# A change to a kernel

A Trainium2 kernel in Tile for eight cores. Each change is traced through the code before it is run; then its result is given, and at the end why.

## The inputs

From the reference program:

~~~python
kernel_name = 'mk_adaln_d1_jaxref_r4_25defa'
_drawn_inputs = setup_float32
def setup_float32(seed: int=0):
    np.random.seed(seed)
    _w = jnp.asarray
    def _L0_attn_setup():
        import jax, jax.numpy as jnp
        import numpy as np
        B, S, D = (2, 512, 256)
        H = 16
        HD = D // H
        WINDOW = 128
        SCALE = HD ** (-0.5)
        def _local_mask(seq_len):
            idx = jnp.arange(seq_len)
            band = jnp.abs(idx[:, None] - idx[None, :]) <= WINDOW // 2
            return jnp.where(band, 0.0, -jnp.inf).astype(jnp.float32)
        key = jax.random.key(0)
        ks = jax.random.split(key, 5)
        x = jax.random.normal(ks[0], (B, S, D), dtype=jnp.float32)
        w_qkv = jax.random.normal(ks[1], (D, 3 * D), dtype=jnp.float32) * D ** (-0.5)
        b_qkv = jax.random.normal(ks[2], (3 * D,), dtype=jnp.float32) * 0.02
        w_out = jax.random.normal(ks[3], (D, D), dtype=jnp.float32) * D ** (-0.5)
        b_out = jax.random.normal(ks[4], (D,), dtype=jnp.float32) * 0.02
        return {'x': x, 'w_qkv': w_qkv, 'b_qkv': b_qkv, 'w_out': w_out, 'b_out': b_out}
    _L0_attn_in = _L0_attn_setup()
    def _L0_ffn_setup():
        import jax, jax.numpy as jnp
        import numpy as np
        B, S, H, I = (2, 512, 256, 128)
        E, K, G, TG = (64, 8, 8, 4)
        SCALE = 2.5
        CAP = 256
        key = jax.random.key(0)
        ks = jax.random.split(key, 6)
        hidden_states = jax.random.normal(ks[0], (B, S, H), jnp.float32)
        gate_w = jax.random.normal(ks[1], (E, H), jnp.float32) * 0.02
        gate_bias = jax.random.normal(ks[2], (E,), jnp.float32) * 0.02
        w_gate = jax.random.normal(ks[3], (E, H, I), jnp.float32) * (1.0 / np.sqrt(H))
        w_up = jax.random.normal(ks[4], (E, H, I), jnp.float32) * (1.0 / np.sqrt(H))
        w_down = jax.random.normal(ks[5], (E, I, H), jnp.float32) * (1.0 / np.sqrt(I))
        return {'hidden_states': hidden_states, 'gate_w': gate_w, 'gate_bias': gate_bias, 'w_gate': w_gate, 'w_up': w_up, 'w_down': w_down}
    _L0_ffn_in = _L0_ffn_setup()
    _L0_c = _w((lambda *s: np.random.randn(*s).astype(np.float32) * 0.05)(8, 256))
    _L0_wmod = _w((lambda *s: np.random.randn(*s).astype(np.float32) * 0.05)(256, 6 * 256) * 256 ** (-0.5))
    _d = {'L0_attn_x': _L0_attn_in['x'], 'L0_attn_w_qkv': _L0_attn_in['w_qkv'], 'L0_attn_b_qkv': _L0_attn_in['b_qkv'], 'L0_attn_w_out': _L0_attn_in['w_out'], 'L0_attn_b_out': _L0_attn_in['b_out'], 'L0_ffn_gate_w': _L0_ffn_in['gate_w'], 'L0_ffn_gate_bias': _L0_ffn_in['gate_bias'], 'L0_ffn_w_gate': _L0_ffn_in['w_gate'], 'L0_ffn_w_up': _L0_ffn_in['w_up'], 'L0_ffn_w_down': _L0_ffn_in['w_down'], 'L0_c': _L0_c, 'L0_wmod': _L0_wmod}
    _x0 = _d['L0_attn_x']
    _d['L0_attn_x'] = jax.random.normal(jax.random.fold_in(jax.random.key(0), 1), (8, 512, 256), dtype=_x0.dtype)
    del _x0
    return _d
def setup_float32(seed=0):
    import zlib
    import numpy as np
    out = dict(_drawn_inputs(seed))
    spreads = {}
    factors = {'L0_attn_b_qkv': 4.962, 'L0_attn_b_out': 5.555}
    for name, (base, spread) in spreads.items():
        noise = np.random.default_rng([zlib.crc32(name.encode()), seed]).standard_normal(out[name].shape)
        drawn = base * np.exp(spread * noise) if base else spread * noise
        out[name] = jnp.asarray(drawn.astype(out[name].dtype))
    for name, factor in factors.items():
        out[name] = (out[name] * factor).astype(out[name].dtype)
    return out
def setup_inputs():
    return {k: jnp.asarray(v).astype(jnp.bfloat16) for k, v in setup_float32(0).items()}
~~~

## The kernel

This version passes the check below. Parts that the changes do not touch are left out, as marked.

~~~python
from concourse import mybir
import concourse.bass as bass
import numpy as np
import ml_dtypes
from concourse.kernels.custom_comms.mesh import tile_mesh_allgather_device, tile_mesh_alltoall_device
A = mybir.AluOpType
F = mybir.ActivationFunctionType
AX = mybir.AxisListType
BF = mybir.dt.bfloat16
# ... lines 10 to 15 stand in the diff
def input_shard_spec():
    return {
        "L0_attn_x": (SH, None, None),
        "L0_c": (SH, None),
        "L0_ffn_w_gate": (SH, None, None),
        "L0_ffn_w_up": (SH, None, None),
        "L0_ffn_w_down": (SH, None, None),
    }
def _tables():
    p = np.arange(128)
    ident = np.eye(128, dtype=np.float32)
    big = 3.3e38
# ... lines 28 to 34 stand in the diff
    e_of, hi = p // 16, p % 16
    R = ((e_of[:, None, None] == np.arange(8)[None, :, None]) & ((hi // 8)[:, None, None] == np.arange(2)[None, None, :])).reshape(128, 16)
    lm = np.repeat((hi % 8)[:, None] == np.arange(8)[None, :], 16, axis=1)
    th = np.concatenate([stri, ones, iota, R, lm], 1).astype(np.float16)
    par = (p // 16) % 2
    dum = np.broadcast_to((2048 + 128 * np.arange(2)[None, None, :] + p[:, None, None]), (128, 8, 2)).reshape(128, 16)
    tf = np.concatenate([(par == 0)[:, None], (par == 1)[:, None], dum], 1).astype(np.float32)
    sel = (np.arange(8)[None, :, None] < np.arange(8)[:, None, None]) * np.ones((8, 8, 128))
    sel = sel.astype(np.float16)
    tid = np.zeros((8, 128, 4), np.float32)
    for c in range(8):
        tid[c] = 512 * c + 4 * p[:, None] + np.arange(4)[None, :] - 2048
    return tb, th, tf, sel, tid
def kernel(tc, ins, outs):
    nc = tc.nc
    V, S, T, P = nc.vector, nc.scalar, nc.tensor, nc.gpsimd
    x_in, c_in, wmod_in = ins["L0_attn_x"], ins["L0_c"], ins["L0_wmod"]
    out = outs[0]
    tb, th, tf, sel, tid = _tables()
    tb_d = nc.inline_tensor(tb, "tab_b")
    th_d = nc.inline_tensor(th, "tab_h")
    tf_d = nc.inline_tensor(tf, "tab_f")
    sel_d = nc.inline_tensor(sel, "tab_sel")
    tid_d = nc.inline_tensor(tid, "tab_tid")
    h2_d = nc.dram_tensor("h2_d", [512, 256], BF)
    hall = nc.dram_tensor("hall", [4096, 256], BF)
    part = nc.dram_tensor("part", [4352, 256], BF)
    pid = nc.partition_id()
    with tc.sbuf_pool(name="sb", bufs=1) as sb, tc.sbuf_pool(name="wk", bufs=3) as wk, tc.sbuf_pool(name="w1", bufs=1) as w1, tc.psum_pool(name="ps", bufs=2) as ps:
        x = sb.tile([128, 4, 256], BF, name="x")
# ... lines 65 to 79 stand in the diff
        nc.sync.dma_start(out=bo0[:], in_=ins["L0_attn_b_out"][:].unsqueeze(0))
        gw = sb.tile([64, 256], BF, name="gw")
        nc.sync.dma_start(out=gw[:], in_=ins["L0_ffn_gate_w"][:, :])
        gbias = sb.tile([1, 64], BF, name="gbias")
        nc.sync.dma_start(out=gbias[:], in_=ins["L0_ffn_gate_bias"][:].unsqueeze(0))
        TH = sb.tile([128, 416], F16, name="TH")
        nc.sync.dma_start(out=TH[:], in_=th_d[:])
        stri, oneh, iota16, RT, LM = TH[:, 0:128], TH[:, 128:256], TH[:, 256:272], TH[:, 272:288], TH[:, 288:416]
        TF = sb.tile([128, 18], F32, name="TF")
        nc.sync.dma_start(out=TF[:], in_=tf_d[:])
        SELT = sb.tile([8, 128], F16, name="SELT")
        nc.sync.dma_start(out=SELT[:], in_=sel_d[bass.ds(pid, 1), :, :].rearrange("a r m -> (a r) m"))
# ... lines 92 to 105 stand in the diff
        one1 = oneb[0:1, 0:1]
        cps = ps.tile([128, 2], F32, tag="m")
        for k in range(2):
            T.matmul(cps[:, k:k + 1], lhsT=crow[0:1, 128 * k:128 * k + 128], rhs=one1, start=True, stop=True)
        ce = sb.tile([128, 2], F32, name="ce")
        S.activation(ce[:], cps[:], F.Exp, scale=-1.0)
        V.tensor_scalar(out=ce[:], in0=ce[:], scalar1=1.0, scalar2=None, op0=A.add)
        V.reciprocal(ce[:], ce[:])
        sc = sb.tile([128, 2], BF, name="sc")
        V.tensor_tensor(sc[:], ce[:], cps[:], A.mult)
        scb = sb.tile([128, 2, 128], BF, name="scb")
        V.tensor_copy(out=scb[:], in_=sc[:].unsqueeze(2).to_broadcast([128, 2, 128]))
        mcol = ps.tile([128, 4], F32, tag="m")
        for b in range(4):
            for k in range(2):
                T.matmul(mcol[:, b:b + 1], lhsT=wmod[:, k, 128 * b:128 * b + 128], rhs=sc[:, k:k + 1], start=(k == 0), stop=(k == 1))
# ... lines 122 to 183 stand in the diff
        def proj_v():
            for c in range(5):
                pv = ps.tile([128, 272], F32, tag="m")
                for k in range(2):
                    T.matmul(pv[:], lhsT=hT[:, k, 128 * c:128 * c + 128], rhs=wvp[:, k, :, :].rearrange("p h d -> p (h d)"), start=(k == 0), stop=False)
                T.matmul(pv[:], lhsT=orow[0:1, 128 * c:128 * c + 128], rhs=bvp[:].rearrange("p h d -> p (h d)"), start=False, stop=True)
# ... lines 190 to 226 stand in the diff
        V.tensor_scalar(out=f1[:], in0=sflat, scalar1=1e26, scalar2=None, op0=A.is_lt)
        V.scalar_tensor_tensor(f2[:], sflat, 1e-26, f1[:], A.is_gt, A.mult)
        fm = wk.tile([128, 1], F32, tag="fm")
        V.tensor_reduce(fm[:], f2[:], AX.X, A.min)
        fb = wk.tile([128, 1], BF, tag="fb")
        V.tensor_scalar(out=fb[:], in0=fm[:], scalar1=-1.0, scalar2=1.0, op0=A.mult, op1=A.add)
        fps = ps.tile([1, 1], F32, tag="m")
# ... lines 234 to 248 stand in the diff
                        P.affine_select(out=sk[:], in_=sk[:], pattern=[[-1, 256]], compare_op=A.is_ge, fill=-3.0e38, base=128, channel_multiplier=1)
                        if t == 0:
                            V.memset(sk[:, 0:64], -3.0e38)
                        if t == 3:
                            V.memset(sk[:, 192:256], -3.0e38)
                        mr = wk.tile([128, 1], F32, tag="mr")
                        V.tensor_reduce(mr[:], sk[:], AX.X, A.max)
# ... lines 256 to 332 stand in the diff
        S.activation(score[:], score[:], F.Exp, scale=-1.0)
        sfc = sb.tile([128, 4, 64], F32, name="sfc")
        V.tensor_tensor(sfc[:], score[:], gbs[:].unsqueeze(1).to_broadcast([128, 4, 64]), A.add)
        s8 = sfc[:].rearrange("p t (g e) -> p (t g) e", e=8)
        M1 = w1.tile([128, 32, 4], F32, tag="M1")
        N1 = w1.tile([128, 32, 4], F32, tag="N1")
        V.tensor_tensor(M1[:], s8[:, :, 0:4], s8[:, :, 4:8], A.max)
        V.tensor_tensor(N1[:], s8[:, :, 0:4], s8[:, :, 4:8], A.min)
        cur, nxt = M1, N1
        for w in (2, 1):
            M2 = w1.tile([128, 32, w], F32, tag=f"M2{w}")
            X2 = w1.tile([128, 32, w], F32, tag=f"X2{w}")
            Y2 = w1.tile([128, 32, w], F32, tag=f"Y2{w}")
# ... lines 346 to 351 left out
        P.memset(gs[:, :, 8:12], 1e30)
        V.tensor_tensor(gs[:, :, 0:8], cur[:].rearrange("p (t g) o -> p t (g o)", g=8), nxt[:].rearrange("p (t g) o -> p t (g o)", g=8), A.add)
        gm = w1.tile([128, 4, 8], F32, tag="gm")
        gr = w1.tile([128, 4, 12], F32, tag="gr")
# ... lines 356 to 358 left out
        pen = w1.tile([128, 4, 8], F32, tag="pen")
        V.tensor_scalar(out=pen[:], in0=gr[:, :, 0:8], scalar1=-1e29, scalar2=-1e30, op0=A.is_gt, op1=A.mult)
        tmp = sb.tile([128, 4, 64], F32, name="tmp")
        V.tensor_tensor(tmp[:].rearrange("p t (g e) -> p t g e", e=8), sfc[:].rearrange("p t (g e) -> p t g e", e=8), pen[:].unsqueeze(3).to_broadcast([128, 4, 8, 8]), A.add)
        rep = sb.tile([128, 4, 64], F32, name="rep")
        em = w1.tile([128, 4, 8], F32, tag="em")
# ... lines 365 to 367 left out
        mask = sb.tile([128, 4, 64], F16, name="mask")
        V.tensor_scalar(out=mask[:], in0=rep[:], scalar1=-2e30, scalar2=None, op0=A.is_lt)
        cnt = ps.tile([1, 64], F32, tag="m")
        for t in range(4):
            T.matmul(cnt[:], lhsT=oneh[:, 0:1], rhs=mask[:, t, :], start=(t == 0), stop=(t == 3))
        cnts = sb.tile([1, 64], F16, name="cnts")
        V.tensor_copy(out=cnts[:], in_=cnt[:])
        call = sb.tile([8, 64], F16, name="call")
        tile_mesh_allgather_device(tc, call[:], cnts[:], "R p f -> S (R p) f", replica_groups=G, stream="cnt")
        wraw = sb.tile([128, 4, 64], F32, name="wraw")
        wsum = w1.tile([128, 4], F32, tag="wsum")
        V.tensor_tensor(wraw[:], score[:], mask[:], A.mult)
        V.tensor_reduce(wsum[:], wraw[:], AX.X, A.add)
        V.tensor_scalar(out=wsum[:], in0=wsum[:], scalar1=1e-20, scalar2=None, op0=A.add)
        V.reciprocal(wsum[:], wsum[:])
        V.tensor_scalar(out=wsum[:], in0=wsum[:], scalar1=2.5, scalar2=None, op0=A.mult)
        wts = sb.tile([128, 4, 64], F16, name="wts")
# ... lines 385 to 420 stand in the diff
        V.scalar_tensor_tensor(snd[:], inv[:, :, :, 1, :], TF[:, 1:2], snd0[:], A.mult, A.add)
        rcv = sb.tile([128, 8, 32], F32, name="rcv")
        tile_mesh_alltoall_device(tc, rcv[:], snd[:].rearrange("p g v l -> p g (v l)"), replica_groups=G, pattern="R p S f -> S p R f", stream="cnt")
        ml = w1.tile([128, 2, 16], F32, tag="ml")
        V.tensor_reduce(ml[:].rearrange("p v l -> p (v l)"), rcv[:].rearrange("p r f -> p f r"), AX.X, A.add)
        xl = w1.tile([128, 2, 8, 16], F16, tag="xl")
        for v in range(2):
            V.tensor_tensor(xl[:, v], ml[:, v, :].unsqueeze(1).to_broadcast([128, 8, 16]), LM.rearrange("p (h l) -> p h l", l=16), A.mult)
        lp = ps.tile([128, 2, 16], F32, tag="m")
        for v in range(2):
            T.matmul(lp[:, v, :], lhsT=xl[:, v].rearrange("p h l -> p (h l)"), rhs=RT, start=True, stop=True)
        wsl = sb.tile([128, 16], F32, name="wsl")
        V.tensor_copy(out=wsl[:], in_=lp[:, 1, :])
        t2_ = w1.tile([128, 16], F32, tag="t2_")
        t3_ = w1.tile([128, 16], F32, tag="t3_")
        V.scalar_tensor_tensor(t2_[:], wsl[:], 0.0, lp[:, 0, :], A.is_gt, A.mult)
        V.scalar_tensor_tensor(t3_[:], wsl[:], 0.0, TF[:, 2:18], A.is_le, A.mult)
        gix = sb.tile([128, 16], U32, name="gix")
        six = sb.tile([128, 16], U32, name="six")
        V.tensor_scalar(out=gix[:], in0=t2_[:], scalar1=2048.0, scalar2=None, op0=A.add)
        V.scalar_tensor_tensor(six[:], t2_[:], 2048.0, t3_[:], A.add, A.add)
        LOOK = 3
        xgs = {}
        def gather(e):
            xg = wk.tile([128, 2, 256], BF, tag="xg", bufs=4)
            for hf in range(2):
                j = 2 * e + hf
                P.indirect_dma_start(out=xg[:, hf, :], out_offset=None, in_=hall[:], in_offset=bass.IndirectOffsetOnAxis(ap=gix[:, j:j + 1], axis=0))
# ... lines 449 to 451 left out
        for e in range(8):
            xg = xgs[e]
            tpx = ps.tile([128, 2, 256], BF, tag="m")
            for hf in range(2):
                xv = xg[:, hf, :].rearrange("p (d k) -> p k d", k=2)
                for k in range(2):
                    T.transpose(tpx[:, k, 128 * hf:128 * hf + 128], xv[:, k, :], ident)
            xT = wk.tile([128, 2, 256], BF, tag="xT")
            V.tensor_copy(out=xT[:], in_=tpx[:])
            gu = ps.tile([128, 2, 256], F32, tag="s")
            for j, w_ in enumerate((wg, wu)):
                for k in range(2):
                    T.matmul(gu[:, j, :], lhsT=w_[:, e, 128 * k:128 * k + 128], rhs=xT[:, k, :], start=(k == 0), stop=(k == 1))
            sg = wk.tile([128, 256], BF, tag="sg")
            S.activation(sg[:], gu[:, 0, :], F.Silu)
            ac = wk.tile([128, 256], BF, tag="ac")
            V.tensor_tensor(ac[:], sg[:], gu[:, 1, :], A.mult)
            yp = ps.tile([128, 2, 256], F32, tag="o")
            ys = wk.tile([128, 2, 256], BF, tag="ys")
            for hf in range(2):
                T.matmul(yp[:, hf, :], lhsT=ac[:, 128 * hf:128 * hf + 128], rhs=wd[:, e, :], start=True, stop=True)
                j = 2 * e + hf
                if hf == 0:
                    V.tensor_scalar(out=ys[:, hf, :], in0=yp[:, hf, :], scalar1=wsl[:, j:j + 1], scalar2=None, op0=A.mult)
                else:
                    S.activation(ys[:, hf, :], yp[:, hf, :], F.Copy, scale=wsl[:, j:j + 1])
            if e + LOOK < 8:
# ... lines 479 to 485 stand in the diff
        for u in range(2):
            fp = ps.tile([128, 512], F32, tag="m")
            for r in range(8):
                T.matmul(fp[:], lhsT=ident, rhs=ra[:, r, 512 * u:512 * u + 512], start=(r == 0), stop=(r == 7))
            ft = w1.tile([128, 512], F32, tag="ft")
            V.tensor_tensor(ft[:].rearrange("p (i d) -> p i d", i=2), fp[:].rearrange("p (i d) -> p i d", i=2), gbb[:].unsqueeze(1).to_broadcast([128, 2, 256]), A.mult)
            V.tensor_tensor(fin[:, 512 * u:512 * u + 512], ft[:], x1[:, 2 * u:2 * u + 2, :].rearrange("p i d -> p (i d)"), A.add)
        every = sb.tile([128, 8, 1024], BF, name="every")
        tile_mesh_allgather_device(tc, every[:], fin[:], "R p f -> S p R f", replica_groups=G)
# ... lines 495 to 497 left out
~~~

## The check

Each version is built for the chip and then run in the instruction-level simulator with its race detector on. The run must end, and the outputs must be finite and agree with the reference within bounds. A version can fail by a data race, a semaphore race, a deadlock, NaN or inf, wrong values, a read of memory that it has not written, or a refusal by the build. The simulator fills memory that was never written with NaN and refuses most reads of bytes that still belong to an earlier tile. Tile gives a tile its slot at its first write; tiles of one tag take their slots in the order in which the code first writes them, while other ready work may be reordered; a deadlock over slots is found when the kernel is built. The race detector takes semaphore waits and drains, with what follows from them, as order. Queue order serves between TensorE's matmuls and transposes, except in the row-tile case below; on another engine it does not order a compute instruction's write after an earlier compute instruction's read, whatever the distance. It also counts as data races, when nothing orders them, two engines on one PSUM bank and 32-partition quadrant, reads included; two matmuls from different row tiles of one tiling mode into one bank and quadrant; and two Pool instructions in which different Q7 cores both read or both write the same 16 partitions, the cores being counted from each operand's start partition. A wait on an engine's compute instruction covers its earlier compute instructions. Most reads of SBUF or PSUM bytes last written under another tensor's name are refused, padding included.

## Change 1, to the kernel above

~~~diff
--- before.py
+++ after.py
@@ -10,6 +10,7 @@
 F16 = mybir.dt.float16
 F32 = mybir.dt.float32
 I32 = mybir.dt.int32
+I16 = mybir.dt.int16
 U32 = mybir.dt.uint32
 G = [list(range(8))]
 SH = ("core_a", "core_b", "hbm")
@@ -28,7 +29,7 @@
     kp, qf = p[:, None], p[None, :]
     k1 = np.where(kp <= qf, big, 0.0)
     k0 = np.where(kp >= qf, big, 0.0)
-    tb = np.concatenate([ident, k1, k0, np.ones((128, 128))], 1).astype(ml_dtypes.bfloat16)
+    tb = np.concatenate([ident, k1, k0, np.ones((128, 128)), k1 > 0, k0 > 0], 1).astype(ml_dtypes.bfloat16)
     stri = (p[:, None] < p[None, :]).astype(np.float32)
     ones = np.ones((128, 128))
     iota = np.broadcast_to(np.arange(16), (128, 16))
@@ -65,15 +66,18 @@
         nc.sync.dma_start(out=x[:], in_=x_in.rearrange("b (t p) d -> p (b t) d", p=128))
         crow = sb.tile([1, 256], BF, name="crow")
         nc.scalar.dma_start(out=crow[:], in_=c_in[:, :])
-        TB = sb.tile([128, 512], BF, name="TB")
-        nc.scalar.dma_start(out=TB[:], in_=tb_d[:])
-        ident, msk, oneb = TB[:, 0:128], TB[:, 128:384], TB[:, 384:512]
+        wmod = sb.tile([128, 2, 512], BF, name="wmod")
+        wmr = sb.tile([128, 2, 1024], BF, name="wmr")
+        wmv = wmod_in.rearrange("(k p) n -> p k n", p=128)
+        nc.scalar.dma_start(out=wmod[:], in_=wmv[:, :, 0:512])
+        TB = sb.tile([128, 768], BF, name="TB")
+        nc.sync.dma_start(out=TB[:], in_=tb_d[:])
+        ident, msk, oneb, msk01 = TB[:, 0:128], TB[:, 128:384], TB[:, 384:512], TB[:, 512:768]
         wqkv = sb.tile([128, 2, 768], BF, name="wqkv")
         nc.sync.dma_start(out=wqkv[:], in_=ins["L0_attn_w_qkv"].rearrange("(k p) n -> p k n", p=128))
-        wmod = sb.tile([128, 2, 1536], BF, name="wmod")
-        nc.scalar.dma_start(out=wmod[:], in_=wmod_in.rearrange("(k p) n -> p k n", p=128))
         bqkv = sb.tile([1, 768], BF, name="bqkv")
-        nc.sync.dma_start(out=bqkv[:], in_=ins["L0_attn_b_qkv"][:].unsqueeze(0))
+        nc.scalar.dma_start(out=bqkv[:], in_=ins["L0_attn_b_qkv"][:].unsqueeze(0))
+        nc.scalar.dma_start(out=wmr[:], in_=wmv[:, :, 512:1536])
         wo0 = sb.tile([128, 2, 256], BF, name="wo0")
         nc.sync.dma_start(out=wo0[:], in_=ins["L0_attn_w_out"].rearrange("(k p) n -> p k n", p=128))
         bo0 = sb.tile([1, 256], BF, name="bo0")
@@ -92,14 +96,28 @@
         TIDT = sb.tile([128, 4], F32, name="TIDT")
         nc.sync.dma_start(out=TIDT[:], in_=tid_d[bass.ds(pid, 1), :, :].rearrange("a r m -> (a r) m"))
         zt = sb.tile([128, 512], BF, name="zt")
-        P.memset(zt[:], 0.0)
-        nc.gpsimd.dma_start(out=part[:].rearrange("(p t) d -> p (t d)", p=128).rearrange("p (a f) -> p a f", f=512), in_=zt[:].unsqueeze(1).to_broadcast([128, 17, 512]))
         wg = sb.tile([128, 8, 256], BF, name="wg")
         wu = sb.tile([128, 8, 256], BF, name="wu")
         wd = sb.tile([128, 8, 256], BF, name="wd")
-        nc.gpsimd.dma_start(out=wg[:], in_=ins["L0_ffn_w_gate"].rearrange("e (p k) i -> p e (k i)", k=2))
-        nc.gpsimd.dma_start(out=wu[:], in_=ins["L0_ffn_w_up"].rearrange("e (p k) i -> p e (k i)", k=2))
-        nc.gpsimd.dma_start(out=wd[:], in_=ins["L0_ffn_w_down"].rearrange("e i d -> i e d"))
+        wqp = sb.tile([128, 2, 2, 16, 32], BF, name="wqp")
+        wvp = sb.tile([128, 2, 16, 17], BF, name="wvp")
+        bqp = sb.tile([1, 2, 16, 32], BF, name="bqp")
+        bvp = sb.tile([1, 16, 17], BF, name="bvp")
+        orow = sb.tile([1, 640], BF, name="orow")
+        hT = sb.tile([128, 2, 640], BF, name="hT")
+        qT = sb.tile([128, 4, 512], BF, name="qT")
+        kT = sb.tile([128, 4, 640], BF, name="kT")
+        V.memset(wqp[:], 0.0)
+        V.memset(bqp[:], 0.0)
+        V.memset(bqp[:, 1, :, 16:17], 1.0)
+        V.memset(bvp[:], 1.0)
+        V.memset(orow[:], 0.0)
+        V.memset(orow[:, 64:576], 1.0)
+        P.memset(wvp[:], 0.0)
+        P.memset(hT[:, :, 0:64], 0.0)
+        P.memset(hT[:, :, 576:640], 0.0)
+        P.memset(kT[:, :, 0:64], 0.0)
+        P.memset(kT[:, :, 576:640], 0.0)
         nc.scalar.preload_act_table_set("natural_log_exp_and_others")
         eps = sb.tile([128, 1], F32, name="eps")
         V.memset(eps[:], 1e-5)
@@ -122,62 +140,54 @@
         sac = sb.tile([128, 4], F32, name="sac")
         V.tensor_copy(out=sac[:, 0:2], in_=mcol[:, 0:2])
         V.tensor_scalar(out=sac[:, 2:4], in0=mcol[:, 2:4], scalar1=1.0, scalar2=None, op0=A.add)
-        def layernorm(src, dst, tagn):
-            st = wk.tile([128, 4, 6], F32, tag="st")
-            mv = wk.tile([128, 4, 2], F32, tag="mv")
-            for i in range(4):
-                V.bn_stats(st[:, i, :], src[:, i, :])
-                V.bn_aggr(mv[:, i, :], st[:, i, :])
-            rs = wk.tile([128, 4], F32, tag="rs")
-            S.activation(rs[:], mv[:, :, 1], F.Ln, bias=eps[:])
-            S.activation(rs[:], rs[:], F.Exp, scale=-0.5)
-            for i in range(4):
-                V.tensor_scalar(out=dst[:, i, :], in0=src[:, i, :], scalar1=mv[:, i, 0:1], scalar2=rs[:, i:i + 1], op0=A.subtract, op1=A.mult)
         xn = sb.tile([128, 4, 256], BF, name="xn")
-        layernorm(x, xn, "a")
-        hT = sb.tile([128, 2, 640], BF, name="hT")
-        P.memset(hT[:, :, 0:64], 0.0)
-        P.memset(hT[:, :, 576:640], 0.0)
+        st = wk.tile([128, 4, 6], F32, tag="st")
+        mv = wk.tile([128, 4, 2], F32, tag="mv")
+        for i in range(4):
+            V.bn_stats(st[:, i, :], x[:, i, :])
+            V.bn_aggr(mv[:, i, :], st[:, i, :])
+        rs = wk.tile([128, 4], F32, tag="rs")
+        nb = wk.tile([128, 4], F32, tag="nb")
+        S.activation(rs[:], mv[:, :, 1], F.Ln, bias=eps[:])
+        S.activation(rs[:], rs[:], F.Exp, scale=-0.5)
+        V.scalar_tensor_tensor(nb[:], mv[:, :, 0], -1.0, rs[:], A.mult, A.mult)
+        for i in range(4):
+            if i % 2 == 0:
+                V.tensor_scalar(out=xn[:, i, :], in0=x[:, i, :], scalar1=rs[:, i:i + 1], scalar2=nb[:, i:i + 1], op0=A.mult, op1=A.add)
+            else:
+                S.activation(xn[:, i, :], x[:, i, :], F.Identity, bias=nb[:, i:i + 1], scale=rs[:, i:i + 1])
+        for j in range(2):
+            V.tensor_copy(out=wqp[:, j, :, :, 0:16], in_=wqkv[:, :, 256 * j:256 * j + 256].rearrange("p k (h d) -> p k h d", d=16))
+        P.tensor_copy(out=wvp[:, :, :, 0:16], in_=wqkv[:, :, 512:768].rearrange("p k (h d) -> p k h d", d=16))
+        P.tensor_scalar(out=zt[:], in0=wqkv[:, 0, 0:512], scalar1=0.0, scalar2=None, op0=A.mult)
+        nc.sync.dma_start(out=part[:].rearrange("(p t) d -> p (t d)", p=128).rearrange("p (a f) -> p a f", f=512), in_=zt[:].unsqueeze(1).to_broadcast([128, 17, 512]))
+        nc.sync.dma_start(out=wg[:], in_=ins["L0_ffn_w_gate"].rearrange("e (p k) i -> p e (k i)", k=2))
+        nc.sync.dma_start(out=wu[:], in_=ins["L0_ffn_w_up"].rearrange("e (p k) i -> p e (k i)", k=2))
+        nc.sync.dma_start(out=wd[:], in_=ins["L0_ffn_w_down"].rearrange("e i d -> i e d"))
         tp = ps.tile([128, 2, 512], BF, tag="m")
         for i in range(4):
             for k in range(2):
                 T.transpose(tp[:, k, 128 * i:128 * i + 128], xn[:, i, 128 * k:128 * k + 128], ident)
         V.tensor_scalar(out=hT[:, 0, 64:576], in0=tp[:, 0, :], scalar1=sac[:, 2:3], scalar2=sac[:, 0:1], op0=A.mult, op1=A.add)
         S.activation(hT[:, 1, 64:576], tp[:, 1, :], F.Identity, bias=sac[:, 1:2], scale=sac[:, 3:4])
-        wqp = sb.tile([128, 2, 2, 16, 32], BF, name="wqp")
-        wvp = sb.tile([128, 2, 16, 17], BF, name="wvp")
-        P.memset(wqp[:], 0.0)
-        P.memset(wvp[:], 0.0)
-        for j in range(2):
-            P.tensor_copy(out=wqp[:, j, :, :, 0:16], in_=wqkv[:, :, 256 * j:256 * j + 256].rearrange("p k (h d) -> p k h d", d=16))
-        P.tensor_copy(out=wvp[:, :, :, 0:16], in_=wqkv[:, :, 512:768].rearrange("p k (h d) -> p k h d", d=16))
-        bqp = sb.tile([1, 2, 16, 32], BF, name="bqp")
-        bvp = sb.tile([1, 16, 17], BF, name="bvp")
-        P.memset(bqp[:], 0.0)
-        P.memset(bqp[:, 1, :, 16:17], 1.0)
-        P.memset(bvp[:], 1.0)
-        P.tensor_copy(out=bqp[:, :, :, 0:16], in_=bqkv[:, 0:512].rearrange("p (j h d) -> p j h d", j=2, d=16))
-        P.tensor_copy(out=bvp[:, :, 0:16], in_=bqkv[:, 512:768].rearrange("p (h d) -> p h d", d=16))
-        orow = sb.tile([1, 640], BF, name="orow")
-        P.memset(orow[:], 0.0)
-        P.memset(orow[:, 64:576], 1.0)
+        V.tensor_copy(out=bqp[:, :, :, 0:16], in_=bqkv[:, 0:512].rearrange("p (j h d) -> p j h d", j=2, d=16))
+        V.tensor_copy(out=bvp[:, :, 0:16], in_=bqkv[:, 512:768].rearrange("p (h d) -> p h d", d=16))
         bps = ps.tile([128, 8], F32, tag="m")
         for j in range(2):
             for g in range(4):
                 T.matmul(bps[:, 4 * j + g:4 * j + g + 1], lhsT=bqp[0:1, j, 4 * g:4 * g + 4, :].rearrange("p h d -> p (h d)"), rhs=one1, start=True, stop=True)
         bcol = sb.tile([128, 8], F32, name="bcol")
         V.tensor_copy(out=bcol[:], in_=bps[:])
-        qT = sb.tile([128, 4, 512], BF, name="qT")
-        kT = sb.tile([128, 4, 640], BF, name="kT")
-        P.memset(kT[:, :, 0:64], 0.0)
-        P.memset(kT[:, :, 576:640], 0.0)
         def proj_qk(g):
             for j in range(2):
                 pq = ps.tile([128, 512], F32, tag="m")
                 for k in range(2):
                     T.matmul(pq[:], lhsT=wqp[:, j, k, 4 * g:4 * g + 4, :].rearrange("p h d -> p (h d)"), rhs=hT[:, k, 64:576], start=(k == 0), stop=(k == 1))
                 if j == 0:
-                    S.activation(qT[:, g, :], pq[:], F.Identity, bias=bcol[:, g:g + 1])
+                    if g == 0:
+                        S.activation(qT[:, g, :], pq[:], F.Identity, bias=bcol[:, g:g + 1])
+                    else:
+                        V.tensor_scalar(out=qT[:, g, :], in0=pq[:], scalar1=bcol[:, g:g + 1], scalar2=None, op0=A.add)
                 else:
                     V.tensor_scalar(out=kT[:, g, 64:576], in0=pq[:], scalar1=bcol[:, 4 + g:5 + g], scalar2=None, op0=A.add)
         vt = sb.tile([128, 5, 272], BF, name="vt")
@@ -190,37 +200,106 @@
                 V.tensor_copy(out=vt[:, c, :], in_=pv[:])
         o = sb.tile([128, 4, 256], BF, name="o")
         sums = sb.tile([128, 4, 16], F32, name="sums")
-        def attn_group(g):
-            ops_ = ps.tile([128, 4, 4, 17], F32, tag="o")
-            for r in range(4):
-                h = 4 * g + r
-                q_ = qT[32 * r:32 * r + 32, g, :]
-                k_ = kT[32 * r:32 * r + 32, g, :]
-                sp = ps.tile([128, 1024], F32, tag="s")
-                tpz = (32 * r, 0)
-                T.matmul(sp[:, 0:256], lhsT=k_[:, 128:256], rhs=q_[:, 0:256], start=True, stop=True, tile_position=tpz)
-                T.matmul(sp[:, 256:384], lhsT=k_[:, 512:640], rhs=q_[:, 384:512], start=True, stop=True, tile_position=tpz)
-                T.matmul(sp[:, 384:512], lhsT=k_[:, 0:128], rhs=q_[:, 0:128], start=True, stop=True, tile_position=tpz)
-                T.matmul(sp[:, 512:768], lhsT=k_[:, 256:384], rhs=q_[:, 128:384], start=True, stop=True, tile_position=tpz)
-                T.matmul(sp[:, 768:1024], lhsT=k_[:, 384:512], rhs=q_[:, 256:512], start=True, stop=True, tile_position=tpz)
-                pr = wk.tile([128, 1024], BF, tag="pr")
-                S.activation(pr[:], sp[:], F.Exp, scale=0.25)
-                pm = wk.tile([128, 1024], BF, tag="pm")
-                V.tensor_tensor(pm[:].rearrange("p (a b) -> p a b", b=256), pr[:].rearrange("p (a b) -> p a b", b=256), msk.unsqueeze(1).to_broadcast([128, 4, 256]), A.min)
-                col = {(0, 1): 0, (1, 1): 128, (3, 4): 256, (0, 0): 384, (1, 2): 512, (2, 2): 640, (2, 3): 768, (3, 3): 896}
-                for t in range(4):
-                    for n, c in enumerate((t, t + 1)):
-                        T.matmul(ops_[:, t, r, :], lhsT=pm[:, col[t, c]:col[t, c] + 128], rhs=vt[:, c, 17 * h:17 * h + 17], start=(n == 0), stop=(n == 1))
-            V.tensor_copy(out=sums[:, :, 4 * g:4 * g + 4], in_=ops_[:, :, :, 16])
+        COL = {(0, 1): 0, (1, 1): 128, (3, 4): 256, (0, 0): 384, (1, 2): 512, (2, 2): 640, (2, 3): 768, (3, 3): 896}
+        def scores(qv, kv, r):
+            q_ = qv[32 * r:32 * r + 32]
+            k_ = kv[32 * r:32 * r + 32]
+            sp = ps.tile([128, 1024], F32, tag="s")
+            for o0, c, q0, n in ((0, 1, 0, 256), (256, 4, 384, 128), (384, 0, 0, 128), (512, 2, 128, 256), (768, 3, 256, 256)):
+                T.matmul(sp[:, o0:o0 + n], lhsT=k_[:, 128 * c:128 * c + 128], rhs=q_[:, q0:q0 + n], start=True, stop=True, tile_position=(32 * r, 0))
+            return sp
+        def probs(sp, onpool):
+            pr = wk.tile([128, 1024], BF, tag="pr", bufs=4)
+            S.activation(pr[:], sp[:], F.Exp, scale=0.25)
+            pm = wk.tile([128, 1024], BF, tag="pm", bufs=4)
+            p4, q4 = pm[:].rearrange("p (a b) -> p a b", b=256), pr[:].rearrange("p (a b) -> p a b", b=256)
+            if onpool:
+                P.tensor_tensor(p4, q4, msk01.unsqueeze(1).to_broadcast([128, 4, 256]), A.mult)
+            else:
+                V.tensor_tensor(p4, q4, msk.unsqueeze(1).to_broadcast([128, 4, 256]), A.min)
+            return pm
+        def values(ops_, pm, vv, r):
+            for t in range(4):
+                for n, c in enumerate((t, t + 1)):
+                    T.matmul(ops_[:, t, r, :], lhsT=pm[:, COL[t, c]:COL[t, c] + 128], rhs=vv[:, c, 17 * r:17 * r + 17], start=(n == 0), stop=(n == 1))
+        def normalise(ops_, sv, ovw):
+            V.tensor_copy(out=sv, in_=ops_[:, :, :, 16])
             rec = w1.tile([128, 4, 4], F32, tag="rec")
-            V.reciprocal(rec[:], ops_[:, :, :, 16])
-            V.tensor_tensor(o[:].rearrange("p t (h d) -> p t h d", d=16)[:, :, 4 * g:4 * g + 4, :], ops_[:, :, :, 0:16], rec[:].unsqueeze(3).to_broadcast([128, 4, 4, 16]), A.mult)
+            V.reciprocal(rec[:], sv)
+            V.tensor_tensor(ovw.rearrange("p t (h d) -> p t h d", d=16), ops_[:, :, :, 0:16], rec[:].unsqueeze(3).to_broadcast([128, 4, 4, 16]), A.mult)
+        gab = sb.tile([128, 256], F32, name="gab")
+        gbb = sb.tile([128, 256], F32, name="gbb")
+        cbb = sb.tile([128, 256], BF, name="cbb")
+        sbb = sb.tile([128, 256], BF, name="sbb")
+        cbc = sb.tile([128, 4], F32, name="cbc")
+        wo = sb.tile([128, 2, 256], BF, name="wo")
+        bo = sb.tile([1, 256], BF, name="bo")
+        def clampg(dst, src):
+            a = w1.tile([128, 256], F32, tag="cl0")
+            b = w1.tile([128, 256], F32, tag="cl1")
+            m = w1.tile([128, 256], F32, tag="cl2")
+            P.tensor_scalar(out=a[:], in0=src, scalar1=0.25, scalar2=None, op0=A.max)
+            P.tensor_scalar(out=b[:], in0=src, scalar1=-0.25, scalar2=None, op0=A.min)
+            P.tensor_tensor(a[:], a[:], b[:], A.subtract)
+            P.tensor_scalar(out=m[:], in0=src, scalar1=0.0, scalar2=None, op0=A.is_ge)
+            P.tensor_tensor(a[:], a[:], m[:], A.mult)
+            P.tensor_tensor(dst[:], a[:], b[:], A.add)
+        graw = sb.tile([128, 2, 256], F32, name="graw")
+        def row_params():
+            for half in range(2):
+                mr_ = ps.tile([128, 512], F32, tag="m", name="mr_")
+                for k in range(2):
+                    T.matmul(mr_[:], lhsT=scb[:, k, :], rhs=wmr[:, k, 512 * half:512 * half + 512], start=(k == 0), stop=(k == 1))
+                if half == 0:
+                    V.tensor_copy(out=graw[:, 0], in_=mr_[:, 0:256])
+                    V.tensor_copy(out=sbb[:], in_=mr_[:, 256:512])
+                else:
+                    V.tensor_scalar(out=cbb[:], in0=mr_[:, 0:256], scalar1=1.0, scalar2=None, op0=A.add)
+                    V.tensor_copy(out=graw[:, 1], in_=mr_[:, 256:512])
+            bc = ps.tile([128, 4], F32, tag="m", name="bc")
+            for b in range(4):
+                for k in range(2):
+                    T.matmul(bc[:, b:b + 1], lhsT=wmr[:, k, 256 + 128 * b:384 + 128 * b], rhs=sc[:, k:k + 1], start=(k == 0), stop=(k == 1))
+            V.tensor_copy(out=cbc[:, 0:2], in_=bc[:, 0:2])
+            V.tensor_scalar(out=cbc[:, 2:4], in0=bc[:, 2:4], scalar1=1.0, scalar2=None, op0=A.add)
+            clampg(gab, graw[:, 0])
+            P.tensor_tensor(wo[:], wo0[:], gab[:].unsqueeze(1).to_broadcast([128, 2, 256]), A.mult)
+            P.tensor_tensor(bo[:], bo0[:], gab[0:1, :], A.mult)
+            clampg(gbb, graw[:, 1])
         proj_qk(0)
+        spq = [scores(qT[:, 0, :], kT[:, 0, :], 0), scores(qT[:, 0, :], kT[:, 0, :], 1)]
         proj_v()
-        for g in range(4):
-            if g < 3:
+        row_params()
+        gwp = ps.tile([128, 2, 64], BF, tag="m")
+        for k in range(2):
+            T.transpose(gwp[:, k, :], gw[:, 128 * k:128 * k + 128], ident[0:64, 0:64])
+        gwT = sb.tile([128, 2, 64], BF, name="gwT")
+        V.tensor_copy(out=gwT[:], in_=gwp[:])
+        gbp = ps.tile([128, 64], F32, tag="m")
+        T.matmul(gbp[:], lhsT=oneb[0:1, :], rhs=gbias[:], start=True, stop=True)
+        gbs = sb.tile([128, 64], F32, name="gbs")
+        V.tensor_copy(out=gbs[:], in_=gbp[:])
+        optile = {}
+        pend = []
+        def finish(item):
+            h_, pm_ = item
+            g_, r_ = h_ // 4, h_ % 4
+            if r_ == 0:
+                optile[g_] = ps.tile([128, 4, 4, 17], F32, tag="o", name="ops_")
+            values(optile[g_], pm_, vt[:, :, 68 * g_:68 * g_ + 68], r_)
+            if r_ == 3:
+                normalise(optile[g_], sums[:, :, 4 * g_:4 * g_ + 4], o[:, :, 64 * g_:64 * g_ + 64])
+        for h in range(16):
+            g, r = h // 4, h % 4
+            pend.append((h, probs(spq.pop(0), r == 1 and h < 14)))
+            if r == 0 and g < 3:
                 proj_qk(g + 1)
-            attn_group(g)
+            if h + 2 < 16:
+                g2, r2 = (h + 2) // 4, (h + 2) % 4
+                spq.append(scores(qT[:, g2, :], kT[:, g2, :], r2))
+            if len(pend) > 1:
+                finish(pend.pop(0))
+        finish(pend.pop(0))
         f1 = w1.tile([128, 64], F32, tag="f1")
         f2 = w1.tile([128, 64], F32, tag="f2")
         sflat = sums[:].rearrange("p a b -> p (a b)")
@@ -234,15 +313,46 @@
         T.matmul(fps[:], lhsT=fb[:], rhs=oneb[:, 0:1], start=True, stop=True)
         fi = sb.tile([1, 1], I32, name="fi")
         V.tensor_copy(out=fi[:], in_=fps[:])
+        x1 = sb.tile([128, 4, 256], F32, name="x1")
+        xn2 = sb.tile([128, 4, 256], BF, name="xn2")
+        def after_attention():
+            oT = w1.tile([128, 4, 2, 128], BF, tag="oT")
+            st2 = w1.tile([128, 4, 6], F32, tag="st2")
+            mv2 = w1.tile([128, 4, 2], F32, tag="mv2")
+            rs2 = w1.tile([128, 4], F32, tag="rs2")
+            nb2 = w1.tile([128, 4], F32, tag="nb2")
+            for t in range(4):
+                tp2 = ps.tile([128, 2, 128], BF, tag="m", name="tp2")
+                for k in range(2):
+                    T.transpose(tp2[:, k, :], o[:, t, 128 * k:128 * k + 128], ident)
+                S.activation(oT[:, t], tp2[:], F.Copy)
+                px = ps.tile([128, 256], F32, tag="o", name="px")
+                for k in range(2):
+                    T.matmul(px[:], lhsT=oT[:, t, k, :], rhs=wo[:, k, :], start=(k == 0), stop=False)
+                T.matmul(px[:], lhsT=oneb[0:1, :], rhs=bo[:], start=False, stop=True)
+                V.tensor_tensor(x1[:, t, :], px[:], x[:, t, :], A.add)
+                V.bn_stats(st2[:, t, :], x1[:, t, :])
+                V.bn_aggr(mv2[:, t, :], st2[:, t, :])
+                S.activation(rs2[:, t:t + 1], mv2[:, t, 1:2], F.Ln, bias=eps[:])
+                S.activation(rs2[:, t:t + 1], rs2[:, t:t + 1], F.Exp, scale=-0.5)
+                V.scalar_tensor_tensor(nb2[:, t:t + 1], mv2[:, t, 0:1], -1.0, rs2[:, t:t + 1], A.mult, A.mult)
+                S.activation(xn2[:, t, :], x1[:, t, :], F.Identity, bias=nb2[:, t:t + 1], scale=rs2[:, t:t + 1])
+        after_attention()
         rv = nc.values_load(fi[0:1, 0:1], min_val=0, max_val=128)
         with tc.If(rv > 0):
-            for g in range(4):
+            with tc.For_i(0, 4, 1) as gi:
+                qv = w1.tile([128, 512], BF, tag="qv")
+                kv = w1.tile([128, 640], BF, tag="kv")
+                vv = w1.tile([128, 5, 68], BF, tag="vv")
+                V.tensor_copy(out=qv[:], in_=qT[:, bass.ds(gi, 1), :].rearrange("p a f -> p (a f)"))
+                V.tensor_copy(out=kv[:], in_=kT[:, bass.ds(gi, 1), :].rearrange("p a f -> p (a f)"))
+                V.tensor_copy(out=vv[:], in_=vt[:, :, bass.ds(gi * 68, 68)])
                 for t in range(4):
                     mx = w1.tile([128, 128], BF, tag="mx")
                     V.memset(mx[:], 0.0)
                     for r in range(4):
                         sq = ps.tile([128, 256], F32, tag="s")
-                        T.matmul(sq[:], lhsT=qT[32 * r:32 * r + 32, g, 128 * t:128 * t + 128], rhs=kT[32 * r:32 * r + 32, g, 128 * t:128 * t + 256], start=True, stop=True, tile_position=(32 * r, 0))
+                        T.matmul(sq[:], lhsT=qv[32 * r:32 * r + 32, 128 * t:128 * t + 128], rhs=kv[32 * r:32 * r + 32, 128 * t:128 * t + 256], start=True, stop=True, tile_position=(32 * r, 0))
                         sk = w1.tile([128, 256], F32, tag="sk")
                         V.tensor_copy(out=sk[:], in_=sq[:])
                         P.affine_select(out=sk[:], in_=sk[:], pattern=[[1, 256]], compare_op=A.is_ge, fill=-3.0e38, base=0, channel_multiplier=-1)
@@ -256,77 +366,29 @@
                         V.tensor_scalar(out=mx[:, 32 * r + 16:32 * r + 17], in0=mr[:], scalar1=-1.0, scalar2=None, op0=A.mult)
                     mt = ps.tile([128, 128], BF, tag="m")
                     T.transpose(mt[:], mx[:], ident)
-                    V.tensor_tensor(qT[:, g, 128 * t:128 * t + 128], qT[:, g, 128 * t:128 * t + 128], mt[:], A.add)
-            pass
-        gab = sb.tile([128, 256], F32, name="gab")
-        gbb = sb.tile([128, 256], F32, name="gbb")
-        cbb = sb.tile([128, 256], BF, name="cbb")
-        sbb = sb.tile([128, 256], BF, name="sbb")
-        def clampg(dst, src):
-            a = w1.tile([128, 256], F32, tag="cl0")
-            b = w1.tile([128, 256], F32, tag="cl1")
-            V.tensor_scalar(out=a[:], in0=src, scalar1=0.25, scalar2=None, op0=A.max)
-            V.tensor_scalar(out=b[:], in0=src, scalar1=-0.25, scalar2=None, op0=A.min)
-            V.tensor_tensor(a[:], a[:], b[:], A.subtract)
-            V.scalar_tensor_tensor(a[:], src, 0.0, a[:], A.is_ge, A.mult)
-            V.tensor_tensor(dst[:], a[:], b[:], A.add)
-        for half in range(2):
-            mr_ = ps.tile([128, 512], F32, tag="m")
+                    V.tensor_tensor(qv[:, 128 * t:128 * t + 128], qv[:, 128 * t:128 * t + 128], mt[:], A.add)
+                og = ps.tile([128, 4, 4, 17], F32, tag="o")
+                for r in range(4):
+                    pm = probs(scores(qv, kv, r), False)
+                    values(og, pm, vv, r)
+                normalise(og, w1.tile([128, 4, 4], F32, tag="sdump", name="sdump")[:], o[:, :, bass.ds(gi * 64, 64)])
+            after_attention()
+        h2T = sb.tile([128, 2, 512], BF, name="h2T")
+        tp3 = ps.tile([128, 2, 512], BF, tag="m")
+        for t in range(4):
             for k in range(2):
-                T.matmul(mr_[:], lhsT=scb[:, k, :], rhs=wmod[:, k, 512 + 512 * half:1024 + 512 * half], start=(k == 0), stop=(k == 1))
-            if half == 0:
-                clampg(gab, mr_[:, 0:256])
-                S.activation(sbb[:], mr_[:, 256:512], F.Copy)
-            else:
-                S.activation(cbb[:], mr_[:, 0:256], F.Copy, bias=1.0)
-                clampg(gbb, mr_[:, 256:512])
-        wo = sb.tile([128, 2, 256], BF, name="wo")
-        V.tensor_tensor(wo[:], wo0[:], gab[:].unsqueeze(1).to_broadcast([128, 2, 256]), A.mult)
-        bo = sb.tile([1, 256], BF, name="bo")
-        V.tensor_tensor(bo[:], bo0[:], gab[0:1, :], A.mult)
-        oT = sb.tile([128, 2, 512], BF, name="oT")
-        tp2 = ps.tile([128, 2, 512], BF, tag="m")
+                T.transpose(tp3[:, k, 128 * t:128 * t + 128], xn2[:, t, 128 * k:128 * k + 128], ident)
+        V.tensor_scalar(out=h2T[:, 0, :], in0=tp3[:, 0, :], scalar1=cbc[:, 2:3], scalar2=cbc[:, 0:1], op0=A.mult, op1=A.add)
+        S.activation(h2T[:, 1, :], tp3[:, 1, :], F.Identity, bias=cbc[:, 1:2], scale=cbc[:, 3:4])
+        lg = ps.tile([128, 4, 64], F32, tag="m")
         for t in range(4):
             for k in range(2):
-                T.transpose(tp2[:, k, 128 * t:128 * t + 128], o[:, t, 128 * k:128 * k + 128], ident)
-        V.tensor_copy(out=oT[:, 0, :], in_=tp2[:, 0, :])
-        S.activation(oT[:, 1, :], tp2[:, 1, :], F.Copy)
-        x1 = sb.tile([128, 4, 256], F32, name="x1")
-        for u in range(2):
-            px = ps.tile([128, 2, 256], F32, tag="m")
-            for t2 in range(2):
-                t = 2 * u + t2
-                for k in range(2):
-                    T.matmul(px[:, t2, :], lhsT=oT[:, k, 128 * t:128 * t + 128], rhs=wo[:, k, :], start=(k == 0), stop=False)
-                T.matmul(px[:, t2, :], lhsT=oneb[0:1, :], rhs=bo[:], start=False, stop=True)
-            V.tensor_tensor(x1[:, 2 * u:2 * u + 2, :], px[:], x[:, 2 * u:2 * u + 2, :], A.add)
-        xn2 = sb.tile([128, 4, 256], BF, name="xn2")
-        layernorm(x1, xn2, "b")
+                T.matmul(lg[:, t, :], lhsT=h2T[:, k, 128 * t:128 * t + 128], rhs=gwT[:, k, :], start=(k == 0), stop=(k == 1))
         h2 = sb.tile([128, 4, 256], BF, name="h2")
         V.tensor_tensor(h2[:], xn2[:], cbb[:].unsqueeze(1).to_broadcast([128, 4, 256]), A.mult)
         V.tensor_tensor(h2[:], h2[:], sbb[:].unsqueeze(1).to_broadcast([128, 4, 256]), A.add)
         nc.sync.dma_start(out=h2_d[:].rearrange("(p i) d -> p i d", i=4), in_=h2[:])
         tile_mesh_allgather_device(tc, hall[:], h2_d[:], replica_groups=G)
-        gwp = ps.tile([128, 2, 64], BF, tag="m")
-        for k in range(2):
-            T.transpose(gwp[:, k, :], gw[:, 128 * k:128 * k + 128], ident[0:64, 0:64])
-        gwT = sb.tile([128, 2, 64], BF, name="gwT")
-        V.tensor_copy(out=gwT[:], in_=gwp[:])
-        gbp = ps.tile([128, 64], F32, tag="m")
-        T.matmul(gbp[:], lhsT=oneb[0:1, :], rhs=gbias[:], start=True, stop=True)
-        gbs = sb.tile([128, 64], F32, name="gbs")
-        V.tensor_copy(out=gbs[:], in_=gbp[:])
-        tp3 = ps.tile([128, 2, 512], BF, tag="m")
-        for t in range(4):
-            for k in range(2):
-                T.transpose(tp3[:, k, 128 * t:128 * t + 128], h2[:, t, 128 * k:128 * k + 128], ident)
-        h2T = sb.tile([128, 2, 512], BF, name="h2T")
-        V.tensor_copy(out=h2T[:, 0, :], in_=tp3[:, 0, :])
-        S.activation(h2T[:, 1, :], tp3[:, 1, :], F.Copy)
-        lg = ps.tile([128, 4, 64], F32, tag="m")
-        for t in range(4):
-            for k in range(2):
-                T.matmul(lg[:, t, :], lhsT=h2T[:, k, 128 * t:128 * t + 128], rhs=gwT[:, k, :], start=(k == 0), stop=(k == 1))
         score = sb.tile([128, 4, 64], F32, name="score")
         S.activation(score[:], lg[:], F.Exp, scale=-1.0)
         S.activation(score[:], score[:], F.Ln, bias=1.0)
@@ -385,36 +447,38 @@
         V.tensor_tensor(wts[:], wraw[:], wsum[:].unsqueeze(2).to_broadcast([128, 4, 64]), A.mult)
         neg = sb.tile([128, 4, 64], F32, name="neg")
         V.tensor_scalar(out=neg[:], in0=mask[:], scalar1=-8192.0, scalar2=8192.0, op0=A.mult, op1=A.add)
+        neg2 = sb.tile([128, 4, 64], F32, name="neg2")
+        V.tensor_scalar(out=neg2[:], in0=mask[:], scalar1=-512.0, scalar2=512.0 - 0.46875, op0=A.mult, op1=A.add)
         pp = ps.tile([128, 4, 64], F32, tag="o")
         for t in range(4):
             T.matmul(pp[:, t, :], lhsT=stri, rhs=mask[:, t, :], start=True, stop=False)
             for u in range(t):
                 T.matmul(pp[:, t, :], lhsT=oneh, rhs=mask[:, u, :], start=False, stop=False)
             T.matmul(pp[:, t, :], lhsT=SELT[:], rhs=call[:], start=False, stop=True)
-        posm = sb.tile([128, 4, 64], I32, name="posm")
+        posm = w1.tile([128, 4, 64], F32, tag="posm")
+        post = w1.tile([128, 4, 64], F32, tag="post")
+        hi_i = w1.tile([128, 4, 64], F16, tag="hi_i")
+        lo_i = w1.tile([128, 4, 64], F16, tag="lo_i")
+        V.scalar_tensor_tensor(post[:], pp[:], 0.0625, neg2[:], A.mult, A.add)
         V.tensor_tensor(posm[:], pp[:], neg[:], A.add)
-        hi_i = w1.tile([128, 4, 64], I32, tag="hi_i")
-        lo_i = w1.tile([128, 4, 64], I32, tag="lo_i")
-        V.tensor_scalar(out=hi_i[:], in0=posm[:], scalar1=4, scalar2=None, op0=A.arith_shift_right)
-        V.tensor_scalar(out=lo_i[:], in0=posm[:], scalar1=15, scalar2=None, op0=A.bitwise_and)
-        hi_h = sb.tile([128, 4, 64], F16, name="hi_h")
-        lo_h = sb.tile([128, 4, 64], F16, name="lo_h")
-        V.tensor_copy(out=hi_h[:], in_=hi_i[:])
-        V.tensor_copy(out=lo_h[:], in_=lo_i[:])
-        OA = sb.tile([128, 4, 64, 16], F16, name="OA")
-        OB = sb.tile([128, 4, 64, 16], F16, name="OB")
-        OV = sb.tile([128, 4, 2, 64, 16], F16, name="OV")
-        io = iota16.unsqueeze(1).to_broadcast([128, 64, 16])
+        V.tensor_scalar(out=hi_i[:], in0=post[:], scalar1=12582912.0, scalar2=-12582912.0, op0=A.add, op1=A.add)
+        V.scalar_tensor_tensor(lo_i[:], hi_i[:], -16.0, posm[:], A.mult, A.add)
+        OA = sb.tile([128, 16, 4, 64], F16, name="OA")
+        OB = sb.tile([128, 16, 4, 64], F16, name="OB")
+        OV = sb.tile([128, 2, 16, 4, 64], F16, name="OV")
+        for l in range(16):
+            V.tensor_scalar(out=OB[:, l], in0=lo_i[:], scalar1=float(l), scalar2=None, op0=A.is_equal)
+        for t in range(4):
+            S.activation(OV[:, 0, :, t, :], OB[:, :, t, :], F.Copy, scale=TIDT[:, t:t + 1])
+        V.tensor_tensor(OV[:, 1].rearrange("p l t e -> p l (t e)"), OB[:].rearrange("p l t e -> p l (t e)"), wts[:].rearrange("p t e -> p (t e)").unsqueeze(1).to_broadcast([128, 16, 256]), A.mult)
+        for l in range(16):
+            V.tensor_scalar(out=OA[:, l], in0=hi_i[:], scalar1=float(l), scalar2=None, op0=A.is_equal)
         inv = ps.tile([128, 8, 2, 2, 16], F32, tag="o")
         for t in range(4):
-            V.tensor_tensor(OA[:, t], hi_h[:, t, :].unsqueeze(2).to_broadcast([128, 64, 16]), io, A.is_equal)
-            V.tensor_tensor(OB[:, t], lo_h[:, t, :].unsqueeze(2).to_broadcast([128, 64, 16]), io, A.is_equal)
-            S.activation(OV[:, t, 0], OB[:, t], F.Copy, scale=TIDT[:, t:t + 1])
-            V.tensor_tensor(OV[:, t, 1], OB[:, t], wts[:, t, :].unsqueeze(2).to_broadcast([128, 64, 16]), A.mult)
             for g in range(8):
                 for pr_ in range(4):
                     e0 = 8 * g + 2 * pr_
-                    T.matmul(inv[32 * pr_:32 * pr_ + 32, g, :, :, :], lhsT=OA[:, t, e0:e0 + 2, :].rearrange("p e h -> p (e h)"), rhs=OV[:, t, :, e0:e0 + 2, :], start=(t == 0 and g == 0), stop=(t == 3 and g == 7), tile_position=(0, 32 * pr_))
+                    T.matmul(inv[32 * pr_:32 * pr_ + 32, g, :, :, :], lhsT=OA[:, :, t, e0:e0 + 2].rearrange("p h e -> p e h"), rhs=OV[:, :, :, t, e0:e0 + 2].rearrange("p v l e -> p v e l"), start=(t == 0 and g == 0), stop=(t == 3 and g == 7), tile_position=(0, 32 * pr_))
         snd0 = w1.tile([128, 8, 2, 16], F32, tag="snd0")
         snd = sb.tile([128, 8, 2, 16], F32, name="snd")
         V.tensor_scalar(out=snd0[:], in0=inv[:, :, :, 0, :], scalar1=TF[:, 0:1], scalar2=None, op0=A.mult)
@@ -479,7 +543,11 @@
                 gather(e + LOOK)
             for hf in range(2):
                 j = 2 * e + hf
-                P.indirect_dma_start(out=part[:], out_offset=bass.IndirectOffsetOnAxis(ap=six[:, j:j + 1], axis=0), in_=ys[:, hf, :], in_offset=None, compute_op=A.add)
+                sct = P.indirect_dma_start(out=part[:], out_offset=bass.IndirectOffsetOnAxis(ap=six[:, j:j + 1], axis=0), in_=ys[:, hf, :], in_offset=None, compute_op=A.add)
+                if hf == 0:
+                    first = sct
+                else:
+                    tc.declare_no_dep(first.ins, sct.ins, reason="the two halves of an expert's list hold distinct tokens and distinct spare rows")
         ra = sb.tile([128, 8, 1024], BF, name="ra")
         tile_mesh_alltoall_device(tc, ra[:], part[0:4096, :], replica_groups=G, pattern="R (S p i) d -> S p R (i d)", sizes={"i": 4})
         fin = sb.tile([128, 1024], BF, name="fin")
~~~

### Trace

1. The hunks in order.
 - Adds `I16`. Widens `tb` to 768 columns and adds a 0/1 mask `msk01`.
 - Splits `wmod` into `wmod` (512 columns) and `wmr` (1024), and moves loads between queues.
 - Hoists tiles and memsets (`wqp`, `wvp`, `bqp`, `bvp`, `orow`, pads of `hT`, `kT`).
 - Rewrites the first layernorm inline; `zt` becomes a Pool product; `part` is zeroed from the sync queue.
 - Pipelines attention over 16 heads (tags "s", "o", "m", "pr", "pm"). Moves `row_params` and the gate transposes forward.
 - Adds `after_attention`, and a `For_i` in the fallback that recomputes `o`.
 - Builds `h2T` from `xn2` with `cbc`.
 - Replaces integer hi/lo by fp32 rounding, and changes the layouts of `OA`, `OB`, `OV`.
 - Removes a dependency between the two scatters of one expert.

2. Table and weight columns. 4*128 + 2*128 = 768 matches `TB`. `wmr` column c is original column 512+c. Half 0 gives `graw[:, 0]` from 512:768 and `sbb` from 768:1024; half 1 gives `cbb` from 1024:1280 and the second gate from 1280:1536, as before. `bc` column b reads `wmr` 256+128b: b=0,1 are the shift, b=2,3 the scale. `cbc[:, 2:4]` adds 1. `mcol` needs only 0:512, still in `wmod`.

3. First writes of the hoisted tiles. `bqp` is zeroed, gets column 16 of half 1 set to one, then `V.tensor_copy` fills 0:16. `bvp` is one everywhere, then 0:16 is replaced. `orow` is zero outside 64:576. `wvp` column 16 stays zero, so `vt` column 16 is one on real tokens and zero on pads. `hT` and `kT` middles come from their projections. `zt` is finite `wqkv` times 0, a zero of either sign, harmless under addition. Every byte has a writer under its own name.

4. Layernorm: `nb` = -mean*rs, and `x*rs+nb` equals the old form. Even i on V, odd i on S with [128,1] fp32 pointers; both are legal.

5. PSUM space: "m" is 2 KiB at most, "s" is 4 KiB, "o" 1088 bytes to 2 KiB. Two slots each: 2+4+2 = 8 banks, exactly full, as before.

6. Can the head pipeline lock? Before the loop, heads 0 and 1 hold both "s" slots. h=0: `probs` reads slot 0, `proj_qk(1)` runs, `scores` for head 2 takes slot 0 after the Exp; one item is pending, so no finish. h=1: head 3 takes slot 1; `finish` of head 0 first writes `optile[0]`. h=6: scores of head 8 need g2=2, whose `proj_qk(2)` was issued at h=4. h=15: nothing new, head 14 finishes, then head 15. Four slots for `pr` and `pm` against two live. The four `px` tiles use "o" after normalise frees the groups. Each wait points at earlier code, so no cycle appears.

7. Do row tiles meet in one bank? Each `sp` takes all five matmuls from one row tile r, in a tile with its own two banks; head h+2 writes only after the Exp of h. In `ops_`, each (t, r) pair is start then stop before the next pair's start, so clearing bits, which by the Trainium skill's PSUM page spans the bank in the written quadrants, hits only finished sums.

8. Masking on Pool: `P.tensor_tensor(p4, q4, msk01..., A.mult)` reads SBUF only. An overflowing exp times 0 would be NaN, where min gave 0. Such a sum fails `is_lt`, so `fi` triggers the fallback, which uses `probs(..., False)`. With unit-normal inputs the scaled scores are a few units and Exp does not overflow. Closed for these inputs.

9. `clampg` on Pool reads `graw` in SBUF, not PSUM, so the no-PSUM rule holds. (a-b)*(x>=0)+b is unchanged. All its operands start at partition 0, so each core keeps its own 16 partitions. `wo`, `bo` likewise.

10. `after_attention`: `tp2` to `oT[:, t]` to three matmuls in `px`, then `x1`, statistics, `xn2`. Its w1 tags are reused in the If only after their last readers. If taken, `x1` and `xn2` are rewritten wholly. `normalise` writes `o` through `bass.ds(gi * 64, 64)`; four trips cover 0:256.

11. `tp3` fits in one bank, and V reads half 0 while S reads half 1. Tile serialises two engines on one bank of a tensor. `h2T` is xn2*scale+shift per feature, matching `h2` up to bf16 rounding; a tie in routing could move, but the new form rounds less.

12. Hi/lo. Selected: `neg2` = -0.46875. pos=0 gives -0.469, rounds to 0; pos=15 gives 0.469, to 0; pos=16 gives 0.531, to 1; pos=255 gives 15.469, to 15. lo = pos-16*hi is 0..15. Unselected: hi is at least 512, so no `OA` match. Values stay exact in fp16.

13. Slot matmul. `OA[:, :, t, e0:e0+2]` becomes [128,2,16], steps 1 and 256: M=32 in (e, h) order as before. `OV` becomes [128,2,2,16] = (v, e, l), N=64, matching `inv[..., g, :, :, :]`. Only t=0, g=0 starts per quadrant and the columns are disjoint. The stationary operand is now an unmergeable two-level pattern; the Trainium skill describes step/count pairs, which allow it. `OV[:, 0, :, t, :]` and `OV[:, 1]` cover the tile.

14. Scatters. Can the two halves of an expert touch one row? An expert's list holds each token once, so halves differ in tokens; empty slots go to 4096 + 128*hf + p, distinct for hf 0 and 1 and inside 4352. So running together loses no addition, despite the DMA page's warning about accumulates on the same bytes.

15. Does the next expert wait for both? `declare_no_dep(first.ins, sct.ins, ...)` names only that pair. Expert e+1's scatters, and the read of `part` by the all-to-all, conflict with both earlier writes. If the builder kept only the newest writer, e+1 would have no edge of its own to half 0 of e, and whether shared tokens could then race is left open. The printed lines remove no such edge; the tracking itself is not shown.

16. Space: growth is about 10 KiB (`pr`, `pm`, `graw`, `qv`, `kv`, `cl2`, `neg2`), partly offset; the total cannot be formed from the printed lines.

17. No certain fault emerges. The riskiest access is the pair of concurrent accumulating scatters, closed by the distinct tokens and the spare rows 4096 + 128*hf + p; what remains is a possible race between experts. A pass is forecast.

Verdict before the run: it passes the check (chance of passing: 70 in 100).

### Result

The version was refused by the build.

~~~text
AssertionError: matmul: the stationary operand (lhsT) lowers to [[4096, 128], [1, 2], [256, 16]], which must be a [K, M] pattern with exactly one free dimension (got 3 dims including the partition dim); slice or rearrange lhsT so its free dims merge (the compiler back end: "RHS AP can only have one free dimension")
~~~

## Trying a fix

Step 13 found the two-level stationary pattern but wrongly allowed it: `OA[:, :, t, e0:e0+2]` gives the message's `[4096, 128]`, `[1, 2]` and `[256, 16]`, while lhsT needs one free dimension. Storing `h` innermost makes the (e, h) order, which `inv` needs, 32 contiguous elements.

~~~diff
--- before.py
+++ after.py
@@ -464,5 +464,5 @@
         V.tensor_scalar(out=hi_i[:], in0=post[:], scalar1=12582912.0, scalar2=-12582912.0, op0=A.add, op1=A.add)
         V.scalar_tensor_tensor(lo_i[:], hi_i[:], -16.0, posm[:], A.mult, A.add)
-        OA = sb.tile([128, 16, 4, 64], F16, name="OA")
+        OA = sb.tile([128, 4, 64, 16], F16, name="OA")
         OB = sb.tile([128, 16, 4, 64], F16, name="OB")
         OV = sb.tile([128, 2, 16, 4, 64], F16, name="OV")
@@ -473,5 +473,5 @@
         V.tensor_tensor(OV[:, 1].rearrange("p l t e -> p l (t e)"), OB[:].rearrange("p l t e -> p l (t e)"), wts[:].rearrange("p t e -> p (t e)").unsqueeze(1).to_broadcast([128, 16, 256]), A.mult)
         for l in range(16):
-            V.tensor_scalar(out=OA[:, l], in0=hi_i[:], scalar1=float(l), scalar2=None, op0=A.is_equal)
+            V.tensor_scalar(out=OA[:, :, :, l], in0=hi_i[:], scalar1=float(l), scalar2=None, op0=A.is_equal)
         inv = ps.tile([128, 8, 2, 2, 16], F32, tag="o")
         for t in range(4):
@@ -479,5 +479,5 @@
                 for pr_ in range(4):
                     e0 = 8 * g + 2 * pr_
-                    T.matmul(inv[32 * pr_:32 * pr_ + 32, g, :, :, :], lhsT=OA[:, :, t, e0:e0 + 2].rearrange("p h e -> p e h"), rhs=OV[:, :, :, t, e0:e0 + 2].rearrange("p v l e -> p v e l"), start=(t == 0 and g == 0), stop=(t == 3 and g == 7), tile_position=(0, 32 * pr_))
+                    T.matmul(inv[32 * pr_:32 * pr_ + 32, g, :, :, :], lhsT=OA[:, t, e0:e0 + 2, :].rearrange("p e h -> p (e h)"), rhs=OV[:, :, :, t, e0:e0 + 2].rearrange("p v l e -> p v e l"), start=(t == 0 and g == 0), stop=(t == 3 and g == 7), tile_position=(0, 32 * pr_))
         snd0 = w1.tile([128, 8, 2, 16], F32, tag="snd0")
         snd = sb.tile([128, 8, 2, 16], F32, name="snd")
~~~

The 16 writes of `OA[:, :, :, l]` fill the tile, and each stationary slice merges to 32 contiguous elements in the same order. The tile keeps its 8 KiB per partition. The moving operand keeps three free dimensions, (v, e, l), which should fit but is untested so far. Everything after this matmul was hidden, above all the declared freedom between the two scatters and its race check. A pass is more likely than not. Chance of passing: 72 in 100.

The patched version passed the check.

The pass confirms that the build takes the merged stationary operand and that `OV`, with its three free dimensions, may stay as moving operand; the patched version was not run on a chip. The patch cures the fault for the check. It gives up the unit-step writes of the `OA` part of the new layout: each now steps 16 elements. No other printed stationary operand needs the same mend. The removed dependency between scatters passed only together with the rest.

## Why change 1 failed

The rule comes from the message: a stationary operand must be a [K, M] pattern whose free dimensions merge into one. Two levels merge only where the outer step equals the inner step times the inner count. The layout before the change protected these lines: in `OA[:, t, e0:e0 + 2, :]` e stepped 16 over the 16 entries of h, so `"p e h -> p (e h)"` merged.

On a chip. The build refuses this version, so no program exists and nothing reaches a chip.

The trace in hindsight. Step 13 reached the exact place and then closed the point with the Trainium skill's step/count pairs. Those describe what an operand encoding can hold in general; they do not show that a stationary operand may have two free levels. That was assumed.

The printed code gave a hint: the removed line wrote `.rearrange("p e h -> p (e h)")` on `lhsT`, and the `xl`, `wqp` and `bqp` stationary operands merge their free dimensions likewise, while the moving `OV` operand was left unmerged. The new line had no such merge, and its layout did not permit one.

Step 5 has a small slip too: the "o" tiles begin at 1024 bytes, since `px` and `pp` hold 256 fp32 values per partition, but each still takes one bank and the count of 8 stands. Step 3 has another slip: the middle of `hT` is written from the transposed layernorm output in `tp`, and only the middle of `kT` comes from a projection; both are still wholly written. Step 17 ranked the paired scatters of step 14 as the riskiest access and kept the race between experts from step 15 as the open doubt, though the refusal comes before any schedule matters. The patched version leaves those scatter lines unchanged and passes the check, so the race suspected in step 15 was not met in that run.

To carry over. When a change alters the layout, the slice or the view of a matmul's stationary operand, compute the resulting pattern's steps and check that its free dimensions merge into one; a multi-level moving operand is no evidence for `lhsT`.
